# A change to a kernel

A Trainium2 kernel in Tile. Each change is traced through the code before it is run; then its result is given, and at the end why.

## The inputs

From the reference program:

~~~python
kernel_name = 'mk_adj_preln_d4_adj_128_70de87'
~~~

The reference program's inputs, by name, type and shape:

~~~text
x: float32 [64, 256, 128]
adj: float32 [64, 256, 256]
L0_gnn_Wq: float32 [128, 128]
L0_gnn_bq: float32 [128]
L0_gnn_Wk: float32 [128, 128]
L0_gnn_bk: float32 [128]
L0_gnn_Wv: float32 [128, 128]
L0_gnn_bv: float32 [128]
L0_gnn_Wo: float32 [128, 128]
L0_gnn_bo: float32 [128]
L1_gnn_W_pre: float32 [128, 128]
L1_gnn_a_snd: float32 [128]
L1_gnn_a_rec: float32 [128]
L2_gnn_W0: float32 [128, 128]
L2_gnn_a_src0: float32 [4, 32]
L2_gnn_a_dst0: float32 [4, 32]
L2_gnn_W1: float32 [128, 128]
L2_gnn_a_src1: float32 [4, 32]
L2_gnn_a_dst1: float32 [4, 32]
L3_gnn_W1: float32 [256, 128]
L3_gnn_b1: float32 [128]
L3_gnn_g1: float32 [128]
L3_gnn_be1: float32 [128]
L3_gnn_W2: float32 [256, 128]
L3_gnn_b2: float32 [128]
L3_gnn_g2: float32 [128]
L3_gnn_be2: float32 [128]
~~~

## The kernel

This version passes the check below. Parts that the changes do not touch are left out, as marked.

~~~python
from contextlib import ExitStack
import concourse.bass as bass
import concourse.tile as tile
from concourse import mybir
# ... lines 5 to 10 stand in the diff
P = 128
D = 128
N = 256
# ... lines 14 to 28 stand in the diff
    W0, a_src0, a_dst0, W1, a_src1, a_dst1,
    L3W1, L3b1, L3g1, L3be1, L3W2, L3b2, L3g2, L3be2,
    out,
):
    nc = tc.nc
    V, S, G, T = nc.vector, nc.scalar, nc.gpsimd, nc.tensor
    NBATCH = x.shape[0]
    const = ctx.enter_context(tc.tile_pool(name="const", bufs=1))
    big = ctx.enter_context(tc.tile_pool(name="big", bufs=2))
    work = ctx.enter_context(tc.tile_pool(name="work", bufs=1))
    small = ctx.enter_context(tc.tile_pool(name="small", bufs=2))
    edge = ctx.enter_context(tc.tile_pool(name="edge", bufs=2))
    dram = ctx.enter_context(tc.tile_pool(name="dram", bufs=1, space=bass.MemoryType.DRAM))
    psum_w = ctx.enter_context(tc.tile_pool(name="psum_w", bufs=2, space=bass.MemoryType.PSUM))
    psum = ctx.enter_context(tc.tile_pool(name="psum", bufs=3, space=bass.MemoryType.PSUM))
    psum_a = ctx.enter_context(tc.tile_pool(name="psum_a", bufs=1, space=bass.MemoryType.PSUM))
    def ct(shape, name):
        return const.tile(shape, F32, tag=name, name=name)
    def pt():
        return psum.tile([P, 512], F32, tag="pt", name="pt")
    def load(src, name):
        t = ct(list(src.shape), name)
        nc.sync.dma_start(t, src)
        return t
    def load_row(src, name):
        t = ct([P, D], name)
        nc.sync.dma_start(t, src[None, :].to_broadcast([P, D]))
        return t
    def load_col(src, name):
        t = ct([P, 1], name)
        nc.sync.dma_start(t, src[:, None])
        return t
    ident = ct([P, P], "ident")
    make_identity(nc, ident)
    ones = ct([P, N], "ones")
    V.memset(ones, 1.0)
    m_half = ct([P, NB], "m_half")
    V.memset(m_half, -0.5)
    eps_c = ct([P, 1], "eps")
    V.memset(eps_c, EPS)
    def load_t(src, name):
        raw = work.tile([P, P], F32, tag="wraw", name="wraw", bufs=2)
        nc.sync.dma_start(raw, src)
        p = pt()
        T.transpose(p[:, :P], raw, ident)
        t = ct([P, P], name)
        V.tensor_copy(t, p[:, :P])
        return t
    wq_t, wk_t, wv_t, wo_t = load_t(Wq, "wq"), load_t(Wk, "wk"), load_t(Wv, "wv"), load_t(Wo, "wo")
    bq_c, bk_c = load_col(bq, "bq"), load_col(bk, "bk")
    bv_r, bo_r = load_row(bv, "bv"), load_row(bo, "bo")
    wpre = load(W_pre, "wpre")
    arec = load_col(a_rec, "arec")
    asnd_c = load_col(a_snd, "asnd_c")
    asnd = ct([P, P], "asnd")
    V.tensor_copy(asnd, asnd_c.to_broadcast([P, P]))
    head_rows = ct([P, HEADS], "head_rows")
    V.memset(head_rows, 1.0)
    G.affine_select(out=head_rows, in_=head_rows, compare_op=ALU.is_ge, fill=0.0,
                    base=0, pattern=[[-HD, HEADS]], channel_multiplier=1)
    G.affine_select(out=head_rows, in_=head_rows, compare_op=ALU.is_ge, fill=0.0,
                    base=HD - 1, pattern=[[HD, HEADS]], channel_multiplier=-1)
    eye = ct([P, NB, N], "eye")
    V.memset(eye, 0.0)
    for nb in range(NB):
        V.tensor_copy(eye[:, nb, nb * P:(nb + 1) * P], ident)
    neg_eye = ct([P, NB, N], "neg_eye")
    V.tensor_scalar(neg_eye, eye, -1.0, None, op0=ALU.mult)
    low_eye = ct([P, NB, N], "low_eye")
# ... lines 98 to 104 left out
    def gat_weights(W, a_src, a_dst, n):
        dst = load_heads(a_dst, f"dst{n}")
        dst_b = ct([P, K, P], f"dstb{n}")
        V.tensor_copy(dst_b, dst[:, :, None].to_broadcast([P, K, P]))
        return load(W, f"w{n}"), load_heads(a_src, f"src{n}"), dst_b
    gat0 = gat_weights(W0, a_src0, a_dst0, 0)
    gat1 = gat_weights(W1, a_src1, a_dst1, 1)
    w1a, w1b = load(L3W1[0:D, :], "w1a"), load(L3W1[D:2 * D, :], "w1b")
    w2a, w2b = load(L3W2[0:D, :], "w2a"), load(L3W2[D:2 * D, :], "w2b")
    b1_r, g1_r, be1_r = load_row(L3b1, "b1"), load_row(L3g1, "g1"), load_row(L3be1, "be1")
    b2_r, g2_r, be2_r = load_row(L3b2, "b2"), load_row(L3g2, "g2"), load_row(L3be2, "be2")
    def rows(r):
        return r[:, None, :].to_broadcast([P, NB, D])
    def stats(t):
        st = small.tile([P, NB, 6], F32, tag="st", name="st")
        mv = small.tile([P, NB, 2], F32, tag="mv", name="mv", bufs=4)
        for nb in range(NB):
            V.bn_stats(st[:, nb, :], t[:, nb, :])
            V.bn_aggr(mv[:, nb, :], st[:, nb, :])
        return mv
    def normalised(t, o):
        mv = stats(t)
        yield
        rs = small.tile([P, NB], F32, tag="rs", name="rs")
        V.tensor_scalar(rs, mv[:, :, 1], EPS, None, op0=ALU.add)
        G.tensor_tensor(rs, rs, m_half, op=ALU.pow)
        yield
        yield
        for nb in range(NB):
            V.tensor_scalar(o[:, nb, :], t[:, nb, :], mv[:, nb, 0:1], rs[:, nb:nb + 1],
                            op0=ALU.subtract, op1=ALU.mult)
        yield
    def transposed(t, o, func=AF.Copy):
        p = pt()
        for nb in range(NB):
            T.transpose(p[:, nb * P:(nb + 1) * P], t[:, nb, :], ident)
        yield
        S.activation(o, p[:, :N], func)
        yield
    def ln_relu_t(t, o=None):
        xn = work.tile([P, NB, D], F32, tag="xn", name="xn")
        yield from normalised(t, xn)
        if o is None:
            o = work.tile([P, N], F32, tag="hT", name="hT")
        yield from transposed(xn, o, AF.Relu)
        return o
    def mm(o, lhsT, rhs, start=True, stop=True):
        T.matmul(o, lhsT=lhsT, rhs=rhs, start=start, stop=stop)
    def tokens(hT, w):
        p = pt().rearrange("p (a d) -> p a d", a=4)[:, :NB, :]
        for nb in range(NB):
            mm(p[:, nb, :], hT[:, nb * P:(nb + 1) * P], w)
        return p
    def shifted_exp(e):
        mx = small.tile([P, 8], F32, tag="mx", name="mx")
        V.tensor_reduce(mx, e, axis=AX.X, op=ALU.max)
# ... lines 161 to 167 left out
        for mb in range(NB):
# ... lines 169 to 177 left out
        pc = pt()[:, :8 * width].rearrange("p (h d) -> p h d", h=8)
# ... lines 179 to 185 left out
        qT = work.tile([P, N], F32, tag="qT", name="qT")
        kT = work.tile([P, N], F32, tag="kT", name="kT")
# ... lines 188 to 190 left out
        pv = tokens(hT, wv_t)
        mask = work.tile([P, NB, N], F32, tag="mask", name="mask")
# ... lines 193 to 196 left out
        va = work.tile([P, NB, HEADS, HD + 1], F32, tag="va", name="va")
        V.memset(va[:, :, :, HD:HD + 1], 1.0)
        for nb in range(NB):
# ... lines 200 to 206 left out
        cx = work.tile([P, NB, D], F32, tag="cx", name="cx")
        for nb in range(NB):
            e = big.tile([P, 8, N], F32, tag="e", name="e")
            for h in range(0, HEADS, 4):
                ps = psum_w.tile([P, 4, N], F32, tag="ps", name="ps")
# ... lines 212 to 229 left out
        cT = work.tile([P, N], F32, tag="cT", name="cT")
        yield from transposed(cx, cT)
        po = tokens(cT, wo_t)
        V.tensor_tensor(xt, xt, rows(bo_r), op=ALU.add)
        yield
        V.tensor_tensor(xt, xt, po, op=ALU.add)
# ... lines 236 to 241 left out
        V.tensor_tensor(mk, adT, neg_eye, op=ALU.is_gt)
        off = work.tile([P, NB, N], F32, tag="mask", name="off")
        V.tensor_scalar(off, mk, 1.0, BIG, op0=ALU.subtract, op1=ALU.mult)
# ... lines 245 to 249 left out
        for nb in range(NB):
# ... lines 251 to 254 left out
        lo = work.tile([P, NB, N], F32, tag="lo", name="lo")
        for nb in range(NB):
            V.tensor_scalar(lo[:, nb, :], pe[:, :N], er[:, nb:nb + 1], None, op0=ALU.add)
        yield
        V.scalar_tensor_tensor(lo, lo, SLOPE, lo, op0=ALU.mult, op1=ALU.max)
        V.tensor_tensor(lo, lo, off, op=ALU.add)
        yield
        mx = small.tile([P, NB], F32, tag="mx1", name="mx1")
        z = small.tile([P, NB], F32, tag="z1", name="z1")
        V.tensor_reduce(mx, lo, axis=AX.X, op=ALU.max)
# ... lines 265 to 269 left out
        V.tensor_reduce(z, lo, axis=AX.X, op=ALU.add)
        V.reciprocal(z, z)
        V.tensor_tensor(lo, lo, mk, op=ALU.mult)
        gs = work.tile([P, NB, D], F32, tag="gs", name="gs")
        V.tensor_tensor(gs, ph, z[:, :, None].to_broadcast([P, NB, D]), op=ALU.mult)
        yield
        po = pt().rearrange("p (a d) -> p a d", a=4)[:, :NB, :]
        for sb in range(NB):
# ... lines 278 to 280 left out
        V.tensor_tensor(xt, xt, po, op=ALU.add)
        yield
    def gat(hT, off, weights):
        W, src, dst_b = weights
# ... lines 285 to 290 left out
        wa = work.tile([P, NB, K, KD + 1], F32, tag="wa", name="wa")
        V.memset(wa[:, :, :, KD:KD + 1], 1.0)
        for nb in range(NB):
# ... lines 294 to 296 left out
        for nb in range(NB):
# ... lines 298 to 301 left out
        ps = psum_w.tile([P, K, N], F32, tag="ps", name="pst")
# ... lines 303 to 306 left out
        for nb in range(NB):
# ... lines 308 to 310 left out
        V.scalar_tensor_tensor(e, e, SLOPE, e, op0=ALU.mult, op1=ALU.max)
        yield
        for nb in range(NB):
# ... lines 314 to 318 left out
        pc = yield from weighted_sums(eT, lambda h, jb: wa[:, jb, h % K, :], KD + 1)
# ... lines 320 to 324 left out
        ex = work.tile([P, NB, D], F32, tag="ex", name="ex")
        V.tensor_scalar(ex, o, 0.0, None, op0=ALU.min)
# ... lines 327 to 329 left out
        V.tensor_scalar(ex, ex, 1.0, None, op0=ALU.subtract)
        V.scalar_tensor_tensor(o, o, 0.0, ex, op0=ALU.max, op1=ALU.add)
        yield
        return o
    def pair(shape, name, pool=const):
        return [pool.tile(shape, F32, tag=f"{name}{u}", name=f"{name}{u}") for u in range(2)]
    xin, ad_, x3, adT_ = (pair([P, NB, D], "xin"), pair([P, NB, N], "ad"),
                          pair([P, NB, D], "x3"), pair([P, NB, N], "adT"))
    hT3_, aj_, rs_ = pair([P, N], "hT3"), pair([P, NB, D], "aj"), pair([P, NB, N], "rsij")
# ... lines 339 to 346 left out
        xt, ad, adT, hT3, aj, rs = x3[u], ad_[u], adT_[u], hT3_[u], aj_[u], rs_[u]
        G.tensor_copy(xt, xin[u])
        p = pt()
        for nb in range(NB):
# ... lines 351 to 353 left out
        hT = yield from ln_relu_t(xt)
        yield from mha(hT, ad, xt)
        hT = yield from ln_relu_t(xt)
        yield from attention(hT, adT, xt)
        off = work.tile([P, NB, N], F32, tag="mask", name="off2")
        V.tensor_tensor(off, ad, low_eye, op=ALU.is_gt)
        V.tensor_scalar(off, off, 1.0, BIG, op0=ALU.subtract, op1=ALU.mult)
        hT = yield from ln_relu_t(xt)
        g1 = yield from gat(hT, off, gat0)
        g1T = work.tile([P, N], F32, tag="cT", name="g1T")
        yield from transposed(g1, g1T)
        g2 = yield from gat(g1T, off, gat1)
        V.tensor_tensor(xt, xt, g2, op=ALU.add)
        yield from ln_relu_t(xt, hT3)
        cen = []
        for w, bias in ((w1a, None), (w1b, b1_r)):
# ... lines 370 to 381 left out
        cj, ci = cen
        bi = work.tile([P, NB, D], F32, tag="bi", name="bi")
        V.tensor_tensor(bi, ci, rows(g1_r), op=ALU.mult)
        nc.sync.dma_start(rows_d[u].rearrange("(a p) d -> p a d", p=P), bi)
        V.tensor_tensor(aj, cj, rows(g1_r), op=ALU.mult)
        cjT = work.tile([P, N], F32, tag="cjT", name="cjT")
        ciT = work.tile([P, N], F32, tag="ciT", name="ciT")
        yield from transposed(cj, cjT)
        yield from transposed(ci, ciT)
        sj = work.tile([P, N], F32, tag="sj", name="sj")
        si = work.tile([P, N], F32, tag="si", name="si")
        S.activation(sj, cjT, AF.Square)
        S.activation(si, ciT, AF.Square)
        V.tensor_scalar(ciT, ciT, 2.0, None, op0=ALU.mult)
        yield
        pg = pt().rearrange("p (a n) -> p a n", a=NB)
        for jb in range(NB):
# ... lines 399 to 403 left out
        vr = work.tile([P, NB, N], F32, tag="lo", name="vr")
# ... lines 405 to 410 left out
    def edges(b, u):
# ... lines 412 to 422 left out
        def reduce(n):
# ... lines 424 to 428 left out
            for jb in range(NB):
                mm(agg[g * SG:(g + 1) * SG, n // P, :], dg[:, jb, r * SG:(r + 1) * SG],
                   msgs[n // IC][jb][:, n % IC, :],
                   start=r == 0 and jb == 0, stop=r == SG - 1 and jb == NB - 1)
        start(0)
        yield
        for c in range(N // IC + 1):
            if c + 1 < N // IC:
                start(c + 1)
            for i in range(0, NB * IC, 4):
                if c < N // IC:
                    jb, i0 = divmod(i, IC)
                    ms = msgs[c][jb]
                    for k in range(i0, i0 + 4):
                        n = c * IC + k
                        V.scalar_tensor_tensor(ms[:, k, :], ms[:, k, :], rs[:, jb, n:n + 1], be1_r,
                                               op0=ALU.mult, op1=ALU.add)
                    if i0 + 4 == IC:
                        S.activation(ms, ms, AF.Gelu)
                if c > 0:
                    for k in range(i // 2, i // 2 + 2):
                        reduce((c - 1) * IC + k)
                yield
        ag = work.tile([P, NB, D], F32, tag="ag", name="ag")
        S.activation(ag, agg, AF.Copy)
        yield
        aT = work.tile([P, N], F32, tag="aT", name="aT")
        yield from transposed(ag, aT)
        pu = pt().rearrange("p (a d) -> p a d", a=4)[:, :NB, :]
        for nb in range(NB):
            ns = slice(nb * P, (nb + 1) * P)
            mm(pu[:, nb, :], hT3[:, ns], w2a, stop=False)
            mm(pu[:, nb, :], aT[:, ns], w2b, start=False)
        yield
        uu = work.tile([P, NB, D], F32, tag="uu", name="uu")
        V.tensor_tensor(uu, pu, rows(b2_r), op=ALU.add)
        un = work.tile([P, NB, D], F32, tag="un", name="un")
        yield from normalised(uu, un)
        V.tensor_tensor(un, un, rows(g2_r), op=ALU.mult)
        V.tensor_tensor(un, un, rows(be2_r), op=ALU.add)
        V.tensor_tensor(un, un, xt, op=ALU.add)
        nc.sync.dma_start(out[b].rearrange("(a p) d -> p a d", p=P), un)
    def run(steps):
        n = 0
        for _ in steps:
            n += 1
        return n
    def together(first, n_first, second, n_second):
        done = 0
        for i in range(n_first):
            next(first, None)
            while done * n_first < (i + 1) * n_second:
                next(second, None)
                done += 1
        run(first)
        run(second)
    assert NBATCH % 2 == 0 and NBATCH >= 4
    n_edges = (N // IC + 1) * NB * IC // 4
    load_batch(0, 0)
    load_batch(1, 1)
    n_nodes = run(nodes(0))
    with tc.For_i(0, NBATCH - 2, 2) as i:
        for u in range(2):
            load_batch(i + (u + 2), u)
# ... lines 493 to 498 stand in the diff
        'L3_gnn_W1', 'L3_gnn_b1', 'L3_gnn_g1', 'L3_gnn_be1', 'L3_gnn_W2', 'L3_gnn_b2', 'L3_gnn_g2',
        'L3_gnn_be2']
def kernel(**inputs):
    import numpy as _np
    import concourse.bacc as _bacc
    import concourse.tile as _tile
    from concourse import mybir as _mybir
    from concourse.bass_utils import run_bass_kernel_spmd as _run
    nc = _bacc.Bacc("TRN2", target_bir_lowering=False, num_devices=1)
    arrays, args = {}, []
    for name in _INS:
        a = _np.ascontiguousarray(inputs[name])
        arrays[f"in_{name}_dram"] = a
        args.append(nc.dram_tensor(f"in_{name}_dram", a.shape, _mybir.dt.from_np(a.dtype), kind="ExternalInput").ap())
    shape = tuple(inputs["x"].shape)
    args.append(nc.dram_tensor("out_0_dram", shape, _mybir.dt.float32, kind="ExternalOutput").ap())
    with _tile.TileContext(nc) as tc:
        gnn_stack_kernel(tc, *args)
    r = _run(nc, [arrays], core_ids=[0])
    return r.results[0]["out_0_dram"]
~~~

## The check

Each version is built for the chip and then run in the instruction-level simulator with its race detector on. The run must end, and the outputs must be finite and agree with the reference within bounds. A version can fail by a data race, a semaphore race, a deadlock, NaN or inf, wrong values, a read of memory that it has not written, or a refusal by the build. The simulator fills memory that was never written with NaN and refuses most reads of bytes that still belong to an earlier tile. Tile gives a tile its slot at its first write; tiles of one tag take their slots in the order in which the code first writes them, while other ready work may be reordered; a deadlock over slots is found when the kernel is built.

## Change 1, to the kernel above

~~~diff
--- before.py
+++ after.py
@@ -5,6 +5,9 @@
 from concourse.masks import make_identity
 from concourse._compat import with_exitstack
 F32 = mybir.dt.float32
+BF16 = mybir.dt.bfloat16
+F16 = mybir.dt.float16
+I32 = mybir.dt.int32
 AF = mybir.ActivationFunctionType
 ALU = mybir.AluOpType
 AX = mybir.AxisListType
@@ -14,15 +17,713 @@
 NB = N // P
 HEADS = 8
 HD = D // HEADS
+RG, HG = 4, HEADS // 4
+IC, SG = 16, 32
 K = 4
 KD = D // K
-IC = 16
-SG = 32
+SLOTS, MAXES = 36, 40
+CS = 4
+CHUNKS = SLOTS // CS
+LAG = 1
 EPS = 1e-5
 SLOPE = 0.2
 BIG = 1e30
 @with_exitstack
-def gnn_stack_kernel(
+def listed_pairs(
+    ctx: ExitStack,
+    tc: tile.TileContext,
+    x, adj, Wq, bq, Wk, bk, Wv, bv, Wo, bo, W_pre, a_snd, a_rec,
+    W0, a_src0, a_dst0, W1, a_src1, a_dst1,
+    L3W1, L3b1, L3g1, L3be1, L3W2, L3b2, L3g2, L3be2,
+    out, flag,
+):
+    nc = tc.nc
+    V, S, G, T = nc.vector, nc.scalar, nc.gpsimd, nc.tensor
+    NBATCH = x.shape[0]
+    const = ctx.enter_context(tc.tile_pool(name="const", bufs=1))
+    big = ctx.enter_context(tc.tile_pool(name="big", bufs=2))
+    work = ctx.enter_context(tc.tile_pool(name="work", bufs=1))
+    small = ctx.enter_context(tc.tile_pool(name="small", bufs=2))
+    edge = ctx.enter_context(tc.tile_pool(name="edge", bufs=2))
+    dram = ctx.enter_context(tc.tile_pool(name="dram", bufs=1, space=bass.MemoryType.DRAM))
+    psum_u = ctx.enter_context(tc.tile_pool(name="psum_u", bufs=2, space=bass.MemoryType.PSUM))
+    psum = ctx.enter_context(tc.tile_pool(name="psum", bufs=3, space=bass.MemoryType.PSUM))
+    psum_a = ctx.enter_context(tc.tile_pool(name="psum_a", bufs=1, space=bass.MemoryType.PSUM))
+    def ct(shape, name):
+        return const.tile(shape, F32, tag=name, name=name)
+    def pt():
+        return psum.tile([P, 512], F32, tag="pt", name="pt")
+    def load(src, name):
+        t = ct(list(src.shape), name)
+        nc.sync.dma_start(t, src)
+        return t
+    def load_row(src, name):
+        t = ct([P, D], name)
+        nc.sync.dma_start(t, src[None, :].to_broadcast([P, D]))
+        return t
+    def load_col(src, name):
+        t = ct([P, 1], name)
+        nc.sync.dma_start(t, src[:, None])
+        return t
+    ident = ct([P, P], "ident")
+    make_identity(nc, ident)
+    ident_b = const.tile([P, P], BF16, tag="ident_b", name="ident_b")
+    V.tensor_copy(ident_b, ident)
+    ident_n = const.tile([P, P], BF16, tag="ident_n", name="ident_n")
+    V.tensor_scalar(ident_n, ident, -BIG, None, op0=ALU.mult)
+    ones = ct([P, N], "ones")
+    V.memset(ones, 1.0)
+    m_half = ct([P, NB], "m_half")
+    V.memset(m_half, -0.5)
+    eps_c = ct([P, 1], "eps")
+    V.memset(eps_c, EPS)
+    def load_t(src, name):
+        raw = work.tile([P, P], F32, tag="wraw", name="wraw", bufs=2)
+        nc.sync.dma_start(raw, src)
+        p = pt()
+        T.transpose(p[:, :P], raw, ident)
+        t = ct([P, P], name) if name else work.tile([P, P], F32, tag="wraw_t", name="wraw_t", bufs=1)
+        V.tensor_copy(t, p[:, :P])
+        return t
+    def by_heads(src, bias, first, name):
+        p = load_t(src, None)
+        t = ct([P, HG, RG * 32], name)
+        V.memset(t, 0.0)
+        V.tensor_copy(t.rearrange("p a (r c) -> p (a r) c", c=32)[:, :, 1:1 + HD],
+                      p.rearrange("p (h d) -> p h d", d=HD))
+        c = ct([P, HG], name + "_b")
+        V.memset(c, 0.0)
+        for h in range(HEADS):
+            a, r = divmod(h, RG)
+            V.memset(c[32 * r:32 * r + 1, a:a + 1], first)
+            nc.sync.dma_start(c[32 * r + 1:32 * r + 1 + HD, a:a + 1], bias[h * HD:(h + 1) * HD][:, None])
+        return t, c
+    wq_p, bq_p = by_heads(Wq, bq, 0.0, "wq")
+    wk_p, bk_p = by_heads(Wk, bk, -1.0, "wk")
+    wv_t, wo_t = load_t(Wv, "wv"), load_t(Wo, "wo")
+    va = ct([P, NB, HEADS, 32], "va")
+    V.memset(va, 0.0)
+    V.memset(va[:, :, :, 0:1], 1.0)
+    tiny = ct([P, 32], "tiny")
+    V.memset(tiny, 0.0)
+    V.memset(tiny[:, 0:1], 1e-8)
+    mx_p = ct([P, NB, HG, RG, 32], "mx_p")
+    V.memset(mx_p, 0.0)
+    bv_r, bo_r = load_row(bv, "bv"), load_row(bo, "bo")
+    wpre, wsnd = ct([P, D + 1], "wpre"), ct([P, P], "wsnd")
+    nc.sync.dma_start(wpre[:, :D], W_pre)
+    wpre_t = load_t(W_pre, None)
+    a_c = work.tile([P, 2], F32, tag="a_c", name="a_c")
+    nc.sync.dma_start(a_c[:, 0:1], a_snd[:, None])
+    nc.sync.dma_start(a_c[:, 1:2], a_rec[:, None])
+    wa_p = pt()
+    T.matmul(wa_p[:, :2], lhsT=wpre_t, rhs=a_c, start=True, stop=True)
+    V.tensor_copy(wsnd, wa_p[:, 0:1].to_broadcast([P, P]))
+    V.tensor_copy(wpre[:, D:], wa_p[:, 1:2])
+    eye = work.tile([P, NB, N], F32, tag="off321", name="eye")
+    V.memset(eye, 0.0)
+    for nb in range(NB):
+        V.tensor_copy(eye[:, nb, nb * P:(nb + 1) * P], ident)
+    neg_eye, low_eye = ct([P, NB, N], "neg_eye"), ct([P, NB, N], "low_eye")
+    V.tensor_scalar(neg_eye, eye, -1.0, None, op0=ALU.mult)
+    V.tensor_scalar(low_eye, eye, -3e38, None, op0=ALU.mult)
+    lane = ct([P, 6], "lane")
+    sub1, sub2, snd, rcv, rcv1, rcv5 = (lane[:, c:c + 1] for c in range(6))
+    lane_t = work.tile([6, P], F32, tag="lane_t", name="lane_t")
+    lane_v = work.tile([1, 6, P], F32, tag="off321", name="lane_v")
+    V.memset(lane_v, 0.0)
+    for k in range(K):
+        at = lambda c, o, n: lane_v[:, c, 32 * k + o:32 * k + o + n]
+        V.memset(at(0, 1, 2), -1.0)
+        V.memset(at(0, 4, 2), -1.0)
+        V.memset(at(1, 2, 1), -1.0)
+        V.memset(at(1, 5, 1), -1.0)
+        V.memset(at(2, 0, 3), 1.0)
+        for c in (3, 4, 5):
+            V.memset(at(c, 3, 3), 1.0)
+        V.memset(at(4, 6, 2), -1.0)
+        V.memset(at(5, 6, 2), -5.0)
+    nc.sync.dma_start(lane_t, lane_v.rearrange("o c p -> o (c p)"))
+    lane_p = pt()
+    T.transpose(lane_p[:, :6], lane_t, ident[:6, :6])
+    V.tensor_copy(lane, lane_p[:, :6])
+    mrows = {}
+    for st in "12":
+        mrows[st] = const.tile([P, NB, P], BF16, tag="mrows" + st, name="mrows" + st)
+        V.memset(mrows[st], 0.0)
+    def gat_weights(W, a_src, a_dst, n):
+        st = work.tile([P, P], F32, tag="wraw", name="st", bufs=2)
+        V.memset(st, 0.0)
+        for k in range(K):
+            for c, a in ((0, a_dst), (3, a_src)):
+                for s in range(3):
+                    nc.sync.dma_start(st[k * KD:(k + 1) * KD, 32 * k + c + s:32 * k + c + s + 1], a[k, :][:, None])
+        w_t = load_t(W, None)
+        p = pt()
+        T.matmul(p[:, :P], lhsT=w_t, rhs=st, start=True, stop=True)
+        r = ct([P, P], f"wr{n}")
+        V.tensor_copy(r, p[:, :P])
+        return load(W, f"w{n}"), r
+    gat0 = gat_weights(W0, a_src0, a_dst0, 0)
+    gat1 = gat_weights(W1, a_src1, a_dst1, 1)
+    w2a, w2b = load(L3W2[0:D, :], "w2a"), load(L3W2[D:2 * D, :], "w2b")
+    b1_r, g2_r, be2_r = load_row(L3b1, "b1"), load_row(L3g2, "g2"), load_row(L3be2, "be2")
+    g1_c, be1_c, b2_c = load_col(L3g1, "g1"), load_col(L3be1, "be1"), load_col(L3b2, "b2")
+    def centred(t, o):
+        s = small.tile([P, 1], F32, tag="wsum", name="wsum")
+        V.tensor_reduce(s, t, axis=AX.X, op=ALU.add)
+        V.tensor_scalar(s, s, 1.0 / D, None, op0=ALU.mult)
+        V.tensor_scalar(o, t, s, None, op0=ALU.subtract)
+    w1c, w1s = [], []
+    for h in range(2):
+        w1 = work.tile([P, D], F32, tag="wraw", name="w1raw", bufs=2)
+        nc.sync.dma_start(w1, L3W1[h * D:(h + 1) * D, :])
+        w1c.append(ct([P, D], f"w1c{h}"))
+        centred(w1, w1c[h])
+    centred(b1_r, b1_r)
+    bound, bsq = ct([P, D], "bound"), work.tile([P, D], F32, tag="wraw", name="bsq", bufs=2)
+    for h in range(2):
+        sq = work.tile([P, D], F32, tag="wraw_t", name="wsq", bufs=1)
+        V.tensor_tensor(sq, w1c[h], w1c[h], op=ALU.mult)
+        p = pt()
+        T.matmul(p[:, :D], lhsT=ones[:, :P], rhs=sq, start=True, stop=True)
+        o = (bound, bsq)[h]
+        S.activation(o, p[:, :D], AF.Sqrt, scale=D * 1.01)
+    V.tensor_tensor(bound, bound, bsq, op=ALU.add)
+    S.activation(bsq, b1_r, AF.Abs)
+    V.tensor_tensor(bound, bound, bsq, op=ALU.add)
+    V.tensor_scalar(bound, bound, 1e-30, 1e30, op0=ALU.max, op1=ALU.min)
+    V.tensor_single_scalar(bound.bitcast(I32), bound.bitcast(I32), 0x7F800000, op=ALU.bitwise_and)
+    power = work.tile([P, D], F32, tag="wraw_t", name="power", bufs=1)
+    scales = []
+    for n, (m, c) in enumerate(((-1.0, 268.0 * 2 ** 23), (1.0, -14.0 * 2 ** 23))):
+        V.tensor_copy(power, bound.bitcast(I32))
+        V.tensor_scalar(power, power, m, c, op0=ALU.mult, op1=ALU.add)
+        t = ct([P, D], f"scale{n}")
+        V.tensor_copy(t.bitcast(I32), power)
+        scales.append(t)
+    up_r, down_r = scales
+    for h in range(2):
+        w1s.append(ct([P, D], f"w1s{h}"))
+        V.tensor_tensor(w1s[h], w1c[h], up_r, op=ALU.mult)
+    V.tensor_tensor(b1_r, b1_r, up_r, op=ALU.mult)
+    def column(r, name):
+        p = pt()
+        T.transpose(p[:, :P], r, ident)
+        c = ct([P, 1], name)
+        V.tensor_copy(c, p[:, 0:1])
+        return c
+    b1_c, down_c, down2_c = column(b1_r, "b1_c"), column(down_r, "down_c"), ct([P, 1], "down2_c")
+    V.tensor_scalar(down2_c, down_c, 2.0, None, op0=ALU.mult)
+    V.tensor_tensor(g1_c, g1_c, down_c, op=ALU.mult)
+    key = const.tile([P, N], I32, tag="key", name="key")
+    G.iota(key, pattern=[[-1, N]], base=N + 1, channel_multiplier=0)
+    V.tensor_single_scalar(key, key, 22, op=ALU.logical_shift_left)
+    key_f = key.bitcast(F32)
+    code_i = work.tile([P, NB], I32, tag="code_i", name="code_i")
+    code = ct([P, NB], "code")
+    G.iota(code_i, pattern=[[-P, NB]], base=N + 1, channel_multiplier=-1)
+    V.tensor_copy(code, code_i)
+    ident_h = const.tile([P, P], F16, tag="ident_h", name="ident_h")
+    V.tensor_copy(ident_h, ident)
+    over = ct([P, NB], "over")
+    V.memset(over, 0.0)
+    def rows(r):
+        return r[:, None, :].to_broadcast([P, NB, D])
+    def wt(shape, name, st, dtype=F32, **kw):
+        return work.tile(shape, dtype, tag=name + st, name=name + st, **kw)
+    def sm(shape, name, st):
+        return small.tile(shape, F32, tag=name + st, name=name + st)
+    def stats(t, st):
+        bs, mv = sm([P, NB, 6], "bs", st), sm([P, NB, 2], "mv", st)
+        for nb in range(NB):
+            V.bn_stats(bs[:, nb, :], t[:, nb, :])
+            V.bn_aggr(mv[:, nb, :], bs[:, nb, :])
+        return mv
+    def normalised(t, o, st):
+        mv = stats(t, st)
+        rs = sm([P, NB], "rs", st)
+        V.tensor_scalar(rs, mv[:, :, 1], EPS, None, op0=ALU.add)
+        G.tensor_tensor(rs, rs, m_half, op=ALU.pow)
+        yield
+        for nb in range(NB):
+            V.tensor_scalar(o[:, nb, :], t[:, nb, :], mv[:, nb, 0:1], rs[:, nb:nb + 1],
+                            op0=ALU.subtract, op1=ALU.mult)
+        yield
+    def transposed(t, o, func=AF.Copy):
+        p = pt()
+        for nb in range(NB):
+            T.transpose(p[:, nb * P:(nb + 1) * P], t[:, nb, :], ident)
+        S.activation(o, p[:, :N], func)
+        yield
+    def ln_relu_t(t, st, o=None):
+        xn = wt([P, NB, D], "xn", st)
+        yield from normalised(t, xn, st)
+        if o is None:
+            o = wt([P, N], "hT", st)
+        yield from transposed(xn, o, AF.Relu)
+        return o
+    def mm(o, lhsT, rhs, start=True, stop=True):
+        return T.matmul(o, lhsT=lhsT, rhs=rhs, start=start, stop=stop)
+    def tokens(hT, w):
+        p = pt().rearrange("p (a d) -> p a d", a=4)[:, :NB, :]
+        for nb in range(NB):
+            mm(p[:, nb, :], hT[:, nb * P:(nb + 1) * P], w)
+        return p
+    def mha(hT, ad, adT, xt, st):
+        mask, maskT = wt([P, NB, N], "mask", st, BF16), wt([P, NB, N], "maskT", st, BF16)
+        V.tensor_scalar(mask, ad, 0.0, None, op0=ALU.is_equal)
+        V.tensor_scalar(maskT, adT, 0.0, None, op0=ALU.is_equal)
+        qT, kT = wt([P, HG, N], "qT", st), wt([P, HG, N], "kT", st)
+        p = pt().rearrange("p (a n) -> p a n", a=HG)
+        for a in range(HG):
+            mm(p[:, a], wq_p[:, a], hT)
+        for a in range(HG):
+            V.tensor_scalar(qT[:, a], p[:, a], bq_p[:, a:a + 1], HD ** -0.5, op0=ALU.add, op1=ALU.mult)
+        yield
+        p = pt().rearrange("p (a n) -> p a n", a=HG)
+        for a in range(HG):
+            mm(p[:, a], wk_p[:, a], hT)
+        for a in range(HG):
+            S.activation(kT[:, a], p[:, a], AF.Identity, bias=bk_p[:, a:a + 1])
+        yield
+        pv = tokens(hT, wv_t)
+        for nb in range(NB):
+            V.tensor_tensor(va[:, nb, :, 1:1 + HD], pv[:, nb, :].rearrange("p (h d) -> p h d", h=HEADS),
+                            bv_r.rearrange("p (h d) -> p h d", h=HEADS), op=ALU.add)
+        yield
+        def head(t, r, a, nb=None):
+            return t[32 * r:32 * (r + 1), a, :] if nb is None else t[32 * r:32 * (r + 1), a, nb * P:(nb + 1) * P]
+        for nb in range(NB):
+            for r in range(0, RG, 2):
+                ps = psum_u.tile([P, 2, HG, N], F32, tag="up", name="ps")
+                for j in range(2):
+                    mm(ps[:, j], ident_n, mask[:, nb:nb + 1, :].to_broadcast([P, HG, N]), stop=False)
+                for a in range(HG):
+                    for j in range(2):
+                        mm(ps[:, j, a], head(qT, r + j, a, nb), head(kT, r + j, a), start=False, stop=a == HG - 1)
+                V.tensor_reduce(mx_p[:, nb, :, r:r + 2, 0].rearrange("p a r -> p r a"), ps, axis=AX.X, op=ALU.max)
+                yield
+        pm = pt().rearrange("p (a n) -> p a n", a=HG)
+        for nb in range(NB):
+            for a in range(HG):
+                T.transpose(pm[:, a, nb * P:(nb + 1) * P], mx_p[:, nb, a].rearrange("p r c -> p (r c)"), ident)
+        V.tensor_tensor(qT, qT, pm, op=ALU.add)
+        yield
+        cn = wt([P, HG, N], "cn", st)
+        for nb in range(NB):
+            e = big.tile([P, RG, HG, N], F32, tag="e", name="e", bufs=1)
+            for r in range(0, RG, 2):
+                ps = psum_u.tile([P, 2, HG, N], F32, tag="up", name="ps")
+                for j in range(2):
+                    mm(ps[:, j], ident_n, maskT[:, nb:nb + 1, :].to_broadcast([P, HG, N]), stop=False)
+                for a in range(HG):
+                    for j in range(2):
+                        mm(ps[:, j, a], head(kT, r + j, a, nb), head(qT, r + j, a), start=False, stop=a == HG - 1)
+                S.activation(e[:, r:r + 2], ps, AF.Exp)
+            yield
+            pc = pt().rearrange("p (a n) -> p a n", a=HG)
+            for a in range(HG):
+                for r in range(RG):
+                    mm(pc[32 * r:32 * (r + 1), a, :], tiny, e[:, r, a, :])
+            cz = wt([P, HG, N], "cz", st)
+            S.activation(cz, pc, AF.Copy)
+            yield
+            for r in range(RG):
+                G.tensor_tensor(e[:, r], e[:, r], adT[:, nb:nb + 1, :].to_broadcast([P, HG, N]), op=ALU.mult)
+            yield
+            if nb == 1:
+                G.tensor_tensor(cz, cz, cn, op=ALU.add)
+            pc = pt().rearrange("p (a n) -> p a n", a=HG)
+            for a in range(HG):
+                for r in range(RG):
+                    mm(pc[32 * r:32 * (r + 1), a, :], va[:, nb, a * RG + r, :], e[:, r, a, :])
+            V.tensor_tensor(cn, cz, pc, op=ALU.add)
+            yield
+        pn = pt().rearrange("p (b h c) -> p b h c", b=NB, h=HEADS)
+        for nb in range(NB):
+            for a in range(HG):
+                T.transpose(pn[:, nb, a * RG:(a + 1) * RG].rearrange("p h c -> p (h c)"),
+                            cn[:, a, nb * P:(nb + 1) * P], ident)
+        z = sm([P, NB, HEADS], "z", st)
+        V.reciprocal(z, pn[:, :, :, 0])
+        cx = wt([P, NB, D], "cx", st)
+        for nb in range(NB):
+            V.tensor_tensor(cx[:, nb].rearrange("p (h d) -> p h d", h=HEADS), pn[:, nb, :, 1:1 + HD],
+                            z[:, nb, :, None].to_broadcast([P, HEADS, HD]), op=ALU.mult)
+        yield
+        cT = wt([P, N], "cT", st)
+        yield from transposed(cx, cT)
+        G.tensor_tensor(xt, xt, rows(bo_r), op=ALU.add)
+        po = tokens(cT, wo_t)
+        V.tensor_tensor(xt, xt, po, op=ALU.add)
+        yield
+    def attention(hT, adT, xt, st):
+        off = wt([P, NB, N], "off", st, BF16)
+        V.tensor_tensor(off, adT, neg_eye, op=ALU.is_le)
+        p = pt()
+        for nb in range(NB):
+            mm(p[:, nb * (D + 1):(nb + 1) * (D + 1)], hT[:, nb * P:(nb + 1) * P], wpre)
+        yield
+        g = wt([P, NB, D + 1], "g", st)
+        S.activation(g.rearrange("p a d -> p (a d)"), p[:, :NB * (D + 1)], AF.Copy)
+        yield
+        pe = pt().rearrange("p (a n) -> p a n", a=NB)
+        mm(pe, ident_n, off, stop=False)
+        for nb in range(NB):
+            mm(pe[:, nb, :], wsnd, hT, start=False, stop=nb == NB - 1)
+        mx = sm([P, NB], "mx1", st)
+        V.tensor_reduce(mx, pe, axis=AX.X, op=ALU.max)
+        lo = wt([P, NB, N], "lo", st)
+        for nb in range(NB):
+            S.activation(lo[:, nb, :], pe[:, nb, :], AF.Identity, bias=g[:, nb, D:])
+        yield
+        V.scalar_tensor_tensor(lo, lo, SLOPE, lo, op0=ALU.mult, op1=ALU.max)
+        V.scalar_tensor_tensor(mx, mx, -1.0, g[:, :, D], op0=ALU.mult, op1=ALU.subtract)
+        V.scalar_tensor_tensor(mx, mx, SLOPE, mx, op0=ALU.mult, op1=ALU.min)
+        yield
+        z = sm([P, NB], "z1", st)
+        for nb in range(NB):
+            S.activation(lo[:, nb, :], lo[:, nb, :], AF.Exp, bias=mx[:, nb:nb + 1], accum_out=z[:, nb:nb + 1])
+        yield
+        V.reciprocal(z, z)
+        gs = wt([P, NB, D], "gs", st)
+        V.tensor_tensor(gs, g[:, :, :D], z[:, :, None].to_broadcast([P, NB, D]), op=ALU.mult)
+        yield
+        po = pt().rearrange("p (a d) -> p a d", a=4)[:, :NB, :]
+        for sb in range(NB):
+            for rb in range(NB):
+                mm(po[:, sb, :], lo[:, rb, sb * P:(sb + 1) * P], gs[:, rb, :], start=rb == 0, stop=rb == NB - 1)
+        yield
+        V.tensor_tensor(xt, xt, po, op=ALU.add)
+        yield
+    def gat(hT, off, offT, weights, st):
+        W, wr = weights
+        p = pt()
+        mm(p[:, :N], wr, hT)
+        for nb in range(NB):
+            mm(p[:, N + nb * P:N + (nb + 1) * P], hT[:, nb * P:(nb + 1) * P], W)
+        yield
+        h1, x1 = wt([P, N], "h1", st, BF16), wt([P, N], "x1", st)
+        wa = wt([P, NB, D], "wa", st)
+        S.activation(h1, p[:, :N], AF.Copy)
+        S.activation(wa.rearrange("p b d -> p (b d)"), p[:, N:], AF.Copy)
+        V.scalar_tensor_tensor(x1, h1, sub1, p[:, :N], op0=ALU.mult, op1=ALU.add)
+        yield
+        V.tensor_copy(h1, x1)
+        V.scalar_tensor_tensor(x1, h1, sub2, x1, op0=ALU.mult, op1=ALU.add)
+        ys, ym = wt([P, N], "ys", st, BF16), wt([P, N], "ym", st, BF16)
+        yt = [wt([P, N], f"yt{c}", st, BF16) for c in range(2)]
+        V.tensor_scalar(ys, x1, rcv, snd, op0=ALU.mult, op1=ALU.add)
+        V.tensor_scalar(yt[0], x1, snd, rcv1, op0=ALU.mult, op1=ALU.add)
+        S.activation(yt[1], x1, AF.Identity, scale=snd, bias=rcv5)
+        yield
+        def head(t, k, nb=None):
+            return t[32 * k:32 * (k + 1), :] if nb is None else t[32 * k:32 * (k + 1), nb * P:(nb + 1) * P]
+        m = sm([P, K, NB], "m2", st)
+        for k in range(0, K, 2):
+            ps = psum_u.tile([P, 2, NB, N], F32, tag="up", name="ps")
+            for j in range(2):
+                mm(ps[:, j], ident_n, off, stop=False)
+            for nb in range(NB):
+                for j in range(2):
+                    mm(ps[:, j, nb], head(ys, k + j, nb), head(yt[0], k + j), start=False, stop=nb == NB - 1)
+            V.tensor_reduce(m[:, k:k + 2], ps, axis=AX.X, op=ALU.max)
+            yield
+        mr = mrows[st].rearrange("p b (k c) -> p k b c", k=K)
+        V.scalar_tensor_tensor(m, m, SLOPE, m, op0=ALU.mult, op1=ALU.max)
+        V.tensor_copy(mr[:, :, :, 6], m)
+        V.tensor_tensor(mr[:, :, :, 7], m, mr[:, :, :, 6], op=ALU.subtract)
+        yield
+        p = pt()
+        for nb in range(NB):
+            mm(p[:, nb * P:(nb + 1) * P], mrows[st][:, nb], ident_b)
+        V.tensor_tensor(ym, ys, p[:, :N], op=ALU.add)
+        yield
+        y = big.tile([P, K, NB, N], F32, tag="y" + st, name="y" + st, bufs=1)
+        for k in range(K):
+            ps = psum_u.tile([P, 2, NB, N], F32, tag="up", name="ps")
+            for c in range(2):
+                mm(ps[:, c], ident_n, offT, stop=False)
+            for nb in range(NB):
+                for c in range(2):
+                    mm(ps[:, c, nb], head(yt[c], k, nb), head(ym, k), start=False, stop=nb == NB - 1)
+            S.activation(y[:, k], ps[:, 0], AF.Copy)
+            V.scalar_tensor_tensor(y[:, k], ps[:, 1], SLOPE, y[:, k], op0=ALU.mult, op1=ALU.max)
+            if k % 2:
+                S.activation(y[:, k - 1:k + 1], y[:, k - 1:k + 1], AF.Exp)
+            yield
+        pc = pt().rearrange("p (a n) -> p a n", a=2)
+        for a in range(2):
+            for nb in range(NB):
+                for k in range(K):
+                    ks = slice(k * KD, (k + 1) * KD)
+                    mm(pc[ks, a, :], wa[:, nb, ks] if a == 0 else ones[:, ks], y[:, k, nb, :],
+                       start=nb == 0, stop=nb == NB - 1)
+        yield
+        nd = wt([P, 2, N], "nd", st)
+        S.activation(nd, pc, AF.Copy)
+        yield
+        pn = pt().rearrange("p (a b d) -> p a b d", a=2, b=NB)
+        for a in range(2):
+            for nb in range(NB):
+                T.transpose(pn[:, a, nb, :], nd[:, a, nb * P:(nb + 1) * P], ident)
+        yield
+        z = sm([P, NB, K], "zg", st)
+        pz = pn[:, 1].rearrange("p b (k d) -> p b k d", k=K)
+        V.reciprocal(z, pz[:, :, :, 0])
+        o = wt([P, NB, D], "o", st)
+        V.tensor_tensor(o.rearrange("p b (k d) -> p b k d", k=K), pn[:, 0].rearrange("p b (k d) -> p b k d", k=K),
+                        z[:, :, :, None].to_broadcast([P, NB, K, KD]), op=ALU.mult)
+        yield
+        ex = wt([P, NB, D], "ex", st)
+        G.tensor_scalar(ex, o, 0.0, None, op0=ALU.min)
+        yield
+        S.activation(ex, ex, AF.Exp)
+        G.tensor_scalar(o, o, 0.0, 1.0, op0=ALU.max, op1=ALU.subtract)
+        yield
+        V.tensor_tensor(o, o, ex, op=ALU.add)
+        yield
+        return o
+    def several(shape, name, pool=const, dtype=F32, n=2):
+        return [pool.tile(shape, dtype, tag=f"{name}{u}", name=f"{name}{u}") for u in range(n)]
+    x1_, x2_, ad_, adT_ = (several([P, NB, D], "x1", n=3), several([P, NB, D], "x2"),
+                           several([P, NB, N], "ad"), several([P, NB, N], "adT"))
+    off_, offT_, g1T_ = (several([P, NB, N], "off", dtype=BF16), several([P, NB, N], "offT", dtype=BF16),
+                         several([P, N], "g1T"))
+    hT3_, ag_ = several([P, N], "hT3"), several([P, N], "ag", n=1) * 2
+    cj_, ci_ = several([P, 2, NB, D], "cj", dtype=F16), several([P, 2, N], "ci", dtype=F16)
+    code_d, ws_d = several([SLOTS, N], "code_d", dram, F16), several([2 * SLOTS, N], "ws_d", dram)
+    def first(b):
+        xt, ad, adT = x1_[b % 3], ad_[b % 2], adT_[b % 2]
+        nc.sync.dma_start(xt, x[b].rearrange("(a p) d -> p a d", p=P))
+        nc.sync.dma_start(ad, adj[b].rearrange("(a p) m -> p a m", p=P))
+        yield
+        p = pt()
+        for nb in range(NB):
+            for mb in range(NB):
+                T.transpose(p[:, mb * N + nb * P:mb * N + (nb + 1) * P], ad[:, nb, mb * P:(mb + 1) * P], ident)
+        S.activation(adT.rearrange("p a n -> p (a n)"), p, AF.Copy)
+        yield
+        hT = yield from ln_relu_t(xt, "0")
+        yield from mha(hT, ad, adT, xt, "0")
+    def second(b):
+        xt, ad, adT = x1_[b % 3], ad_[b % 2], adT_[b % 2]
+        hT = yield from ln_relu_t(xt, "1")
+        yield from attention(hT, adT, xt, "1")
+        for a, o in ((ad, off_[b % 2]), (adT, offT_[b % 2])):
+            V.tensor_tensor(o, a, low_eye, op=ALU.is_le)
+        yield
+        hT = yield from ln_relu_t(xt, "1")
+        g1 = yield from gat(hT, off_[b % 2], offT_[b % 2], gat0, "1")
+        yield from transposed(g1, g1T_[b % 2])
+    def third(b):
+        u = b % 2
+        xt, x2, hT3 = x1_[b % 3], x2_[u], hT3_[u]
+        ad = wt([P, NB, N], "ad", "2")
+        nc.sync.dma_start(ad, adj[b].rearrange("(a p) m -> p a m", p=P))
+        g2 = yield from gat(g1T_[u], off_[u], offT_[u], gat1, "2")
+        V.tensor_tensor(x2, xt, g2, op=ALU.add)
+        yield
+        yield from ln_relu_t(x2, "2", hT3)
+        p = pt()
+        for jb in range(NB):
+            mm(p[:, jb * D:(jb + 1) * D], hT3[:, jb * P:(jb + 1) * P], w1s[0])
+        mm(p[:, N:], w1s[1], hT3)
+        yield
+        cj, ci = cj_[u].rearrange("p s a d -> p s (a d)"), ci_[u]
+        S.activation(cj[:, 0], p[:, :N], AF.Copy)
+        S.activation(ci[:, 0], p[:, N:], AF.Identity, bias=b1_c)
+        ciT = wt([P, N], "ciT", "2")
+        V.tensor_scalar(ciT, p[:, N:], b1_c, down2_c, op0=ALU.add, op1=ALU.mult)
+        V.tensor_tensor(cj[:, 1], p[:, :N], cj[:, 0], op=ALU.subtract)
+        V.scalar_tensor_tensor(ci[:, 1], p[:, N:], b1_c, ci[:, 0], op0=ALU.add, op1=ALU.subtract)
+        yield
+        p = pt()
+        mm(p[:, :N], w1c[0], hT3)
+        cjT = wt([P, N], "cjT", "2")
+        S.activation(cjT, p[:, :N], AF.Copy)
+        yield
+        sj, si = wt([P, N], "o", "2"), wt([P, N], "xn", "2")
+        S.activation(sj, cjT, AF.Square)
+        S.activation(si, ciT, AF.Square, scale=0.5)
+        yield
+        pg = pt().rearrange("p (a n) -> p a n", a=NB)
+        for ib in range(NB):
+            cols = slice(ib * P, (ib + 1) * P)
+            mm(pg[:, ib, :], ones[:, :P], sj, stop=False)
+            mm(pg[:, ib, :], si[:, cols], ones, start=False, stop=False)
+            mm(pg[:, ib, :], ciT[:, cols], cjT, start=False)
+        yield
+        rs = wt([P, NB, N], "nd", "2")
+        V.tensor_scalar(rs, pg, 1.0 / D, 0.0, op0=ALU.mult, op1=ALU.max)
+        yield
+        S.activation(rs, rs, AF.Sqrt, bias=eps_c)
+        yield
+        V.reciprocal(rs, rs)
+        yield
+        V.scalar_tensor_tensor(rs, ad, 0.0, rs, op0=ALU.not_equal, op1=ALU.mult)
+        planes = [wt([P, NB, N], f"pl{n}", "2") for n in range(3)]
+        tmp, tops = wt([P, NB, N], "mb", "2"), wt([P, NB, N], "tops", "2").bitcast(I32)
+        adi, rsi = ad.bitcast(I32), rs.bitcast(I32)
+        V.scalar_tensor_tensor(tmp, ad, 0.0, key_f[:, None, :].to_broadcast([P, NB, N]),
+                               op0=ALU.not_equal, op1=ALU.mult)
+        yield
+        def bits(o, t, a, op0, c, op1):
+            V.tensor_scalar(o, t, a, c, op0=op0, op1=op1)
+        def joined(o, a, c, op, d):
+            V.scalar_tensor_tensor(o, a, c, d, op0=op, op1=ALU.bitwise_or)
+        SHR, SHL, AND, LOW = ALU.logical_shift_right, ALU.logical_shift_left, ALU.bitwise_and, 0x3FFFFF
+        joined(planes[0].bitcast(I32), adi, LOW, AND, tmp.bitcast(I32))
+        joined(planes[1].bitcast(I32), rsi, LOW, AND, tmp.bitcast(I32))
+        yield
+        bits(tops, adi, 22, SHR, 10, SHL)
+        joined(tops, rsi, 22, SHR, tops)
+        V.tensor_tensor(planes[2].bitcast(I32), tops, tmp.bitcast(I32), op=ALU.bitwise_or)
+        yield
+        best = wt([P, 3, NB, MAXES], "best", "2")
+        for n in range(3):
+            for nb in range(NB):
+                for r in range(0, MAXES, 8):
+                    V.max(best[:, n, nb, r:r + 8], planes[n][:, nb])
+                    if r + 8 < MAXES:
+                        V.match_replace(planes[n][:, nb], best[:, n, nb, r:r + 8], planes[n][:, nb], 0.0)
+                    yield
+        found = best.rearrange("p n a s -> p n (a s)").bitcast(I32)
+        part = wt([P, 2, NB * MAXES], "part", "2", I32)
+        pair = wt([P, NB, 3, SLOTS], "pair", "2")
+        def slots(t):
+            return t.rearrange("p (a s) -> p a s", a=NB)[:, :, :SLOTS]
+        bits(part[:, 0], found[:, 0], 22, SHR, 0x3FF, AND)
+        V.tensor_copy(pair[:, :, 0], slots(part[:, 0]))
+        V.tensor_tensor(over, over, best[:, 0, :, SLOTS], op=ALU.max)
+        yield
+        for n, a in enumerate((10, 0)):
+            bits(part[:, n], found[:, 2], a, SHR, 22, SHL)
+            joined(pair[:, :, 1 + n].bitcast(I32), slots(found[:, n]), LOW, AND, slots(part[:, n]))
+        yield
+        p = pt()
+        for nb in range(NB):
+            T.transpose(p[:3 * SLOTS, nb * P:(nb + 1) * P], pair[:, nb].rearrange("p c s -> p (c s)"), ident)
+        code16 = wt([SLOTS, N], "code16", "2", F16)
+        rows_t = wt([3 * SLOTS, N], "rows", "2")
+        V.tensor_copy(code16, p[:SLOTS, :N])
+        S.activation(rows_t, p[:3 * SLOTS, :N], AF.Copy)
+        nc.sync.dma_start(code_d[u], code16); print('store',b)
+        nc.sync.dma_start(ws_d[u], rows_t[SLOTS:])
+        yield
+    def load_chunk(b, c):
+        u = b % 2
+        cb = edge.tile([P, CS * N], F16, tag="cb", name="cb", bufs=3)
+        wb, rb = (edge.tile([P, CS * N], F32, tag=t, name=t, bufs=3) for t in ("wb", "rb"))
+        for t, src, row in ((cb, code_d[u], 0), (rb, ws_d[u], SLOTS), (wb, ws_d[u], 0)):
+            row += c * CS
+            nc.sync.dma_start(t, src[row:row + CS].rearrange("s n -> (s n)")[None].to_broadcast([P, CS * N]))
+        return cb, wb, rb
+    def edges(b, loads):
+        u = b % 2
+        agg = psum_a.tile([P, N], F32, tag="agg", name="agg")
+        msgs = {}
+        def chosen(cb):
+            oh = edge.tile([P, NB, CS * N], F16, tag="oh", name="oh", bufs=2)
+            for jb in range(NB):
+                V.tensor_scalar(oh[:, jb], cb, code[:, jb:jb + 1], None, op0=ALU.is_equal)
+            return oh
+        mm(agg, w2a, hT3_[u], stop=False)
+        oh = chosen(loads[0][0])
+        for c in range(CHUNKS + LAG):
+            if c < CHUNKS:
+                _, wb, rb = loads.pop(0)
+                ps = psum_u.tile([P, 2, 2, N], F32, tag="up", name="up")
+                for h in range(2):
+                    for n in range(2):
+                        for jb in range(NB):
+                            mm(ps[:, h], cj_[u][:, n, jb, :], oh[:, jb, h * 2 * N:(h + 1) * 2 * N],
+                               start=n == 0 and jb == 0, stop=False)
+                    for n in range(2):
+                        mm(ps[:, h], ident_h, ci_[u][:, n, None, :].to_broadcast([P, 2, N]), start=False, stop=n == 1)
+                ms = msgs[c] = edge.tile([P, CS, N], F32, tag="ms", name="ms", bufs=3)
+                msf = ms.rearrange("p s n -> p (s n)")
+                V.tensor_tensor(msf, ps.rearrange("p h s n -> p (h s n)"), rb, op=ALU.mult)
+                S.activation(msf, msf, AF.Gelu, bias=be1_c, scale=g1_c)
+                G.tensor_tensor(msf, msf, wb, op=ALU.mult)
+                if c + 3 < CHUNKS:
+                    loads.append(load_chunk(b, c + 3))
+                elif b + 1 < NBATCH:
+                    loads.append(load_chunk(b + 1, c + 3 - CHUNKS)); print('load',b+1,c)
+                if c + 1 < CHUNKS:
+                    oh = chosen(loads[0][0])
+                yield
+                yield
+                yield
+            if c >= LAG:
+                for s in range(CS):
+                    mm(agg, w2b, msgs[c - LAG][:, s], start=False, stop=c - LAG == CHUNKS - 1 and s == CS - 1)
+                    if s % 2:
+                        yield
+        S.activation(ag_[u], agg, AF.Identity, bias=b2_c)
+        yield
+    def fourth(b):
+        xt, hT3, ag = x2_[b % 2], hT3_[b % 2], ag_[b % 2]
+        yield
+        uu = work.tile([P, NB, D], F32, tag="uu", name="uu")
+        p = pt()
+        for nb in range(NB):
+            T.transpose(p[:, nb * P:(nb + 1) * P], ag[:, nb * P:(nb + 1) * P], ident)
+        V.tensor_copy(uu.rearrange("p a d -> p (a d)"), p[:, :N])
+        yield
+        un = work.tile([P, NB, D], F32, tag="un", name="un")
+        yield from normalised(uu, un, "3")
+        V.tensor_tensor(un, un, rows(g2_r), op=ALU.mult)
+        V.tensor_tensor(un, un, rows(be2_r), op=ALU.add)
+        V.tensor_tensor(un, un, xt, op=ALU.add)
+        nc.sync.dma_start(out[b].rearrange("(a p) d -> p a d", p=P), un)
+    def run(steps):
+        n = 0
+        for _ in steps:
+            n += 1
+        return n
+    def together(main, n_main, others):
+        done = [0] * len(others)
+        for i in range(n_main):
+            print(i,end=' ');next(main, None)
+            for k, (gen, n, lo, hi) in enumerate(others):
+                while i >= lo and done[k] * (hi - lo) < (i + 1 - lo) * n and done[k] <= n:
+                    next(gen, None)
+                    done[k] += 1
+        run(main)
+        for gen, *_ in others:
+            run(gen)
+    assert NBATCH >= 3
+    n_steps = 5 * CHUNKS
+    n_first = run(first(0))
+    n_second = run(second(0))
+    run(first(1))
+    n_third = run(third(0))
+    run(second(1))
+    run(first(2))
+    loads = [load_chunk(0, c) for c in range(3)]
+    for b in range(NBATCH):
+        others = []
+        if b > 0:
+            others.append((fourth(b - 1), 6, 1, 12))
+        if b + 1 < NBATCH:
+            others.append((third(b + 1), n_third, 0, n_steps - 16))
+        if b + 2 < NBATCH:
+            others.append((second(b + 2), n_second, 0, n_steps))
+        if b + 3 < NBATCH:
+            others.append((first(b + 3), n_first, 0, n_steps))
+        print('B',b,n_steps,n_first,n_second,n_third)
+        together(edges(b, loads), n_steps, others)
+    run(fourth(NBATCH - 1))
+    p = pt()
+    for nb in range(NB):
+        T.transpose(p[:1, nb * P:(nb + 1) * P], over[:, nb:nb + 1], ident)
+    most = small.tile([1, 1], F32, tag="most", name="most")
+    V.tensor_reduce(most, p[:1, :N], axis=AX.X, op=ALU.max)
+    nc.sync.dma_start(flag, most)
+@with_exitstack
+def every_pair(
     ctx: ExitStack,
     tc: tile.TileContext,
     x, adj, Wq, bq, Wk, bk, Wv, bv, Wo, bo, W_pre, a_snd, a_rec,
@@ -493,6 +1194,18 @@
             together(edges(i + u, u), n_edges, nodes(1 - u), n_nodes)
     together(edges(NBATCH - 2, 0), n_edges, nodes(1), n_nodes)
     run(edges(NBATCH - 1, 1))
+@with_exitstack
+def gnn_stack_kernel(ctx: ExitStack, tc: tile.TileContext, *args):
+    nc = tc.nc
+    dram = ctx.enter_context(tc.tile_pool(name="flag_d", bufs=1, space=bass.MemoryType.DRAM))
+    flag = dram.tile([1, 1], F32, tag="flag", name="flag")
+    listed_pairs(tc, *args, flag)
+    pool = ctx.enter_context(tc.tile_pool(name="flag_s", bufs=1))
+    over = pool.tile([1, 1], I32, tag="over", name="over")
+    nc.sync.dma_start(over, flag.bitcast(I32))
+    more = nc.values_load(over, min_val=0, max_val=2**31 - 1, skip_runtime_bounds_check_because="any bits")
+    with tc.If(more > 0):
+        every_pair(tc, *args)
 _INS = ['x', 'adj', 'L0_gnn_Wq', 'L0_gnn_bq', 'L0_gnn_Wk', 'L0_gnn_bk', 'L0_gnn_Wv', 'L0_gnn_bv',
         'L0_gnn_Wo', 'L0_gnn_bo', 'L1_gnn_W_pre', 'L1_gnn_a_snd', 'L1_gnn_a_rec',
         'L2_gnn_W0', 'L2_gnn_a_src0', 'L2_gnn_a_dst0', 'L2_gnn_W1', 'L2_gnn_a_src1', 'L2_gnn_a_dst1',
~~~

### Trace

1. The diff, hunk by hunk.
   - Header: adds `BF16`, `F16`, `I32`.
   - Constants: `RG, HG = 4, 2`, `IC, SG` moved, `SLOTS, MAXES = 36, 40`, `CS = 4`, `CHUNKS = 9`, `LAG = 1`.
   - New function `listed_pairs`: pools `const`, `big`, `work`, `small`, `edge`, `dram`, and PSUM pools `psum_u`, `psum`, `psum_a`. It has generators `first`, `second`, `third`, `edges`, `fourth`, DRAM pairs `code_d`, `ws_d`, and an interleaver `together`.
   - The old kernel is renamed `every_pair`.
   - New wrapper: DRAM tile `flag`, SBUF tile `over`, `values_load`, and `tc.If(more > 0)` around `every_pair`.

2. PSUM space. `psum_u` holds `[P, 2, HG, N]` F32, 4096 bytes, which is two banks, times 2 bufs = 4. `psum` has 3 tiles of one bank. `psum_a` has `agg` with 256 F32, one bank. The total is 8 of 8. Each matmul output stays in one bank: `ps[:, j]` is 2*256 F32 = 2048 bytes. It closes.

3. SBUF space, roughly. `const` weights and masks take about 25 KiB. The `several` tiles take about 26. `big` is `e`, `y1`, `y2` at 8 KiB each, 24 in all. `edge` is cb 6 + wb 12 + rb 12 + oh 8 + ms 12 = 50. `work` comes to about 64. The sum is near 190 KiB against about 208 usable by the Trainium skill's SBUF page. It closes with room. `listed_pairs` has its own ExitStack, so its pools are released before `every_pair` opens the same kinds.

4. Setup tiles. Does `lane_v` share `off321` with `eye` in a bad order? The last reads of `eye` are the `neg_eye` and `low_eye` instructions, written before `V.memset(lane_v, 0.0)`. One slot suffices. Tag `wraw_t` is used by `load_t(W, None)`, then `wsq`, then `power`. Each earlier user's last read precedes the next first write. It closes.

5. Accumulation groups. In `mha`, `mm(ps[:, j], ident_n, mask..., stop=False)` starts the whole bank of `j`, and later head matmuls use `start=False` in the same bank. In `pc`, several starts share a bank: for `a`, then `r`, each writes a distinct quadrant and half, complete in one matmul. A second start clears bits only, and nothing later accumulates there. In `gat`, `pc[ks, a, :]` opens at `nb == 0` for four separate quadrants and continues at `nb == 1` before the next `a` opens. By the Trainium skill's PSUM page, groups in different quadrants of one bank are independent. It closes.

6. Operand legality. GpSimd instructions such as `G.tensor_tensor(cz, cz, cn...)` and `G.tensor_scalar(ex, o...)` use SBUF tiles only. No VectorE instruction seen takes two PSUM tensor inputs: `V.scalar_tensor_tensor(y[:, k], ps[:, 1], SLOPE, y[:, k], ...)` has one. The small memsets `c[32 * r:32 * r + 1, ...]` start at 0, 32, 64, 96. No refusal found.

7. DRAM tiles: who writes `code_d[u]` and `ws_d[u]`, and when? The writers are only at the end of `third(b)`: `nc.sync.dma_start(code_d[u], code16)` and `nc.sync.dma_start(ws_d[u], rows_t[SLOTS:])`, just before its last `yield`. The reader is `load_chunk(b, c)`. Before the loop, `run(third(0))` writes index 0, and `loads = [load_chunk(0, c) for c in range(3)]` reads index 0. That is in order. Index 1 is first written by `third(1)`, which is a member of `others` at `b = 0`.

8. At what call of `next(main)` does `edges(0)` load from index 1? `loads.append(load_chunk(b + 1, c + 3 - CHUNKS))` runs when `c + 3 >= 9`, first at `c = 6`, with chunk 0. Yields of `edges`: `c = 0` gives 3 (indices 0, 1, 2), since `c >= LAG` is false. Each `c` from 1 to 8 gives 3 + 2 = 5. The first yield of `c = 1` is index 3, and of `c = 6` is 3 + 25 = 28. The load stands before that first yield, so it is issued in the call with `i = 28`.

9. How many steps has `third`? `gat`: the first three yields, 2 for the maximum loop, 1 for `mr`, 1 for `ym`, 4 in the `y` loop, then `pc`, `nd`, `pn`, `o`, and three around `ex`: 3+2+1+1+4+1+1+1+1+3 = 18. After it: `x2` 1 (19); `ln_relu_t` 2 + 1 (22); `p` matmuls 1 (23); `cj`/`ci` 1 (24); `cjT` 1 (25); squares 1 (26); `pg` 1 (27); `rs` scale 1, sqrt 1, reciprocal 1 (30); `tmp` 1 (31); planes 1 (32); `tops` 1 (33). The `best` loop has 3 * 2 * 5 = 30 (63). `part` 1 (64), `pair` 1 (65), final 1 (66). So `n_third = 66`, and the stores are issued in `next` number 66.

10. Pace of `third(1)`. The entry is `(third(b + 1), n_third, 0, n_steps - 16)`, with `n_steps = 45`, so `hi = 29`. After trip `i`, `done` is the least value with `done * 29 >= (i + 1) * 66`. First trip: 3. Middle, `i = 14`: 990/29, so 35. At `i = 27`: 1848/29 = 63.7, so 64. At `i = 28`: 66. The stores are therefore issued in trip 28, but `next(main, None)` comes first in each trip.

11. Could an off-by-one save it? Trip 28 first runs the body of `c = 6`, including `load_chunk(1, 0)`; only then do steps 65 and 66 of `third(1)` run. Trip 27 only resumes the last reduce pair of `c = 5` and stops at yield 27. So the three DMA reads from `code_d[1]` and `ws_d[1]` are written in the code before any write of these tiles. Dependencies follow program order, so no wait on the later store can attach to the earlier read; the store would at most wait for the read. Nothing else ever writes index 1. The read meets DRAM bytes that were never written.

12. For later batches the same order holds: at `b = 1`, chunk 0 of batch 2 is read from index 0 before `third(2)` stores there. It would get batch 0's codes, and so wrong values. This is met after step 11's fault.

13. Remaining places. `loads` has three entries in flight and `cb`, `wb`, `rb` have `bufs=3`. Chunk `c + 3` is written after chunk `c`'s uses are issued, so no slot cycle appears. `ms` has 3 slots and a lag of 1. `agg` is read by `S.activation(ag_[u], agg, ...)` before the next batch's first write. In the wrapper, `flag` is written by the last DMA of `listed_pairs` and then loaded into `over`. No fault there.

14. Weighing. The read of `code_d[1]`/`ws_d[1]` before their first store is certain on every schedule, since it is fixed by trace order, and it is met first. The stale reads for later batches are ranked second. The forecast is a failure through a read of memory never written. It may surface when the tile without a first write is read during tracing or when the simulator sees the unwritten bytes.

Verdict before the run: it reads memory that it has not written, or goes out of bounds (chance of passing: 4 in 100).

### Result

The version produced NaN or inf.

~~~text
NonfiniteError: code_d1_439 has 131072 nan elements, 100%
~~~

## Trying a fix

Step 11 found it: `code_d1_439` is the unwritten `code_d[1]`, and 131072 is 128 * `CS` * `N`, one broadcast `cb` load. `third` must end by trip 27. Likewise `third(b + 1)` overwrites `x2` in trip 7, before `fourth(b - 1)` reads it in trip 8; `fourth` must finish sooner.

~~~diff
--- before.py
+++ after.py
@@ -707,7 +707,7 @@
         others = []
         if b > 0:
-            others.append((fourth(b - 1), 6, 1, 12))
+            others.append((fourth(b - 1), 6, 1, 8))
         if b + 1 < NBATCH:
-            others.append((third(b + 1), n_third, 0, n_steps - 16))
+            others.append((third(b + 1), n_third, 0, n_steps - 18))
         if b + 2 < NBATCH:
             others.append((second(b + 2), n_second, 0, n_steps))
~~~

With `hi` at 27, all 66 steps of `third` are issued by trip 26, ahead of the load in trip 28. With 8, `fourth` makes its fifth call in trip 5, while the `x2` write, the nineteenth call of `third`, stays in trip 7. Both changes only move instructions in program order and add no memory. The remaining risk is a hidden numeric or build fault in the large new function or its `tc.If` fallback. Chance of passing: 82 in 100.

The patched version passed the check.

The run confirms that the patched order passes the check; it was not run on a chip. The patch cures the fault: every store to the staging buffers is now traced before the first prefetch that reads it. It gives up some spread, since `third` and `fourth` share fewer trips with `edges`. The hunk for `fourth` was not run without the other, so the `x2` hazard rests on the count alone.

## Why change 1 failed

The check's rule decides: the simulator fills memory that was never written with NaN, and Tile's dependencies follow traced order, so a read traced before its store cannot wait for it. Before the change, `together` was likely safe: it ran all of `nodes` for a batch before that batch's `edges`, whose loads stand mostly in left-out lines.

The second fault's rule is the mirror image: a tile that the kernel double-buffers itself by rewriting the same tiles, as `x2_[u]`, needs its last read traced before its next write, or the read takes the newer batch's data, here as the residual of an earlier batch.

A chip would be harmed (not run). By the code, the staging buffer would hold leftovers at the first such read, and chunk 0 of each later batch would be read with the codes and weights of two batches earlier.

The trace in hindsight. The fault was found, but the reported kind differed: the verdict named a read of unwritten memory, and the run was reported as NaN or inf. Steps 8 to 11 decided it. Recounted, 66 steps, 64 done after trip 27 and load call 28 all hold.

One sentence of step 11 is false: "Nothing else ever writes index 1". `third(3)`, where `NBATCH` is at least 4, and later odd batches store there too, but only after the faulty read, so the conclusion stands. Step 14 left open how the fault would surface, which the message settles.

Step 12's second effect follows from the same order, and the patched version lacks it. The trace missed another fault, the early overwrite of `x2_[u]`: its tile review in step 13 did not count that buffer's last reader against its next writer.

To carry over. When interleaved Python generators fix the traced order, count the `next` call that issues each cross-batch prefetch against the one that issues its store, including which generator goes first in a trip. Count every double-buffered tile's last reader against its next writer in the same way.
